# A change to a kernel

A Trainium2 kernel in raw Bass. Each change is traced through the code before it is run; then its result is given, and at the end why.

## The inputs

The reference program's inputs, by name, type and shape:

~~~text
x: float32 [2, 1024, 256]
ctx_768: float32 [2, 154, 192]
L0_attn_Wq: float32 [256, 256]
L0_attn_bq: float32 [256]
L0_attn_Wk: float32 [256, 256]
L0_attn_bk: float32 [256]
L0_attn_Wv: float32 [256, 256]
L0_attn_bv: float32 [256]
L0_attn_Wf: float32 [256, 256]
L0_attn_bf: float32 [256]
L0_xattn_Wq: float32 [256, 256]
L0_xattn_bq: float32 [256]
L0_xattn_Wk: float32 [192, 256]
L0_xattn_bk: float32 [256]
L0_xattn_Wv: float32 [192, 256]
L0_xattn_bv: float32 [256]
L0_xattn_Wo: float32 [256, 256]
L0_xattn_bo: float32 [256]
L0_ffn_router_w: float32 [256, 8]
L0_ffn_w1: float32 [8, 256, 704]
L0_ffn_v1: float32 [8, 256, 704]
L0_ffn_w2: float32 [8, 704, 256]
L0_ffn_bias: float32 [256]
L1_attn_W_qkv: float32 [256, 768]
L1_attn_b_qkv: float32 [768]
L1_attn_W_out: float32 [256, 256]
L1_attn_b_out: float32 [256]
L1_xattn_wq: float32 [256, 256]
L1_xattn_bq: float32 [256]
L1_xattn_wk: float32 [192, 256]
L1_xattn_bk: float32 [256]
L1_xattn_wv: float32 [192, 256]
L1_xattn_bv: float32 [256]
L1_xattn_wo: float32 [256, 256]
L1_xattn_bo: float32 [256]
L1_ffn_g1: float32 [256]
L1_ffn_Wq: float32 [256, 256]
L1_ffn_Wdkv: float32 [256, 128]
L1_ffn_Wuk: float32 [128, 256]
L1_ffn_Wuv: float32 [128, 256]
L1_ffn_Wo: float32 [256, 256]
L1_ffn_g2: float32 [256]
L1_ffn_gate_w: float32 [256, 8]
L1_ffn_w1: float32 [8, 256, 512]
L1_ffn_w2: float32 [8, 512, 256]
~~~

## The kernel

This version passes the check below. Parts that the changes do not touch are left out, as marked.

~~~python
from contextlib import ExitStack
import numpy as np
import concourse.bass as bass
from concourse import mybir
F32 = mybir.dt.float32
BF16 = mybir.dt.bfloat16
I32 = mybir.dt.int32
U32 = mybir.dt.uint32
ACT = mybir.ActivationFunctionType
ALU = mybir.AluOpType
AX = mybir.AxisListType
ds = bass.ds
# ... lines 13 to 34 left out
def wait(eng, sem, value, start=0):
# ... lines 36 to 41 left out
def attention_steps(mode, keys):
    steps = []
    for qh in range(2):
        blocks = range(-(-keys // P))
        if mode == "bwd":
            blocks = [b for b in reversed(blocks) if b >= 4 * qh]
        elif mode in ("fwd", "causal"):
# ... lines 49 to 59 left out
def path_lengths(tasks):
    users, kinds, tail = {key: [] for key in tasks}, {}, {}
    for key, (eng, us, lag, needs) in tasks.items():
        for x in needs:
            if x in tasks:
                users[x].append((key, tasks[x][2]))
        same = kinds.setdefault(key[0], [])
        if same:
            users[key[0], same[-1]].append((key, 0.0))
        same.append(key[1])
    def tail_of(key):
        if key not in tail:
            tail[key] = tasks[key][1] + max([lag + tail_of(x) for x, lag in users[key]], default=tasks[key][2])
        return tail[key]
    for key in tasks:
        tail_of(key)
    for key in (("ahead", 0), ("esplit", 0), ("eload", 0)):
        if key in tail:
            tail[key] += 1000.0
    return tail
def order_by(tasks, rank):
    kinds = {}
    for kind, n in tasks:
        kinds.setdefault(kind, []).append(n)
    needs = {key: [x for x in tasks[key][3] if x in tasks] for key in tasks}
    place, free, end, order = {kind: 0 for kind in kinds}, {}, {}, {}
    for _ in range(len(tasks)):
        ready = []
        for kind, numbers in kinds.items():
            if place[kind] < len(numbers):
                key = (kind, numbers[place[kind]])
                if all(x in end for x in needs[key]):
                    eng = tasks[key][0]
                    ready.append((max([free.get(eng, 0.0)] + [end[x] for x in needs[key]]), eng, key))
        first = min(ready)
        start, eng, key = max([x for x in ready if x[1] == first[1] and x[0] <= first[0] + 0.1],
                              key=lambda x: rank[x[2]])
        free[eng] = start + tasks[key][1]
        end[key] = free[eng] + tasks[key][2]
        order.setdefault(eng, []).append(key)
        place[key[0]] += 1
    return order, max([us for eng, us in free.items() if eng != "SP"] + [end.get(("eload", 0), 0.0) - 2.0])
def list_order(tasks):
# ... lines 103 to 106 left out
    for turn in range(150):
        shift = dict(zip(kinds, draw.uniform(-8.0, 8.0, len(kinds))))
        other = {key: (rank if turn % 2 else tail)[key] + shift[key[0]] + draw.uniform(-0.5, 0.5) for key in tasks}
# ... lines 110 to 113 left out
def best_plan(attention, turns, **ranges):
    draw = np.random.RandomState(1)
    best = None
    for turn in range(turns):
        attention.choice = {key: draw.uniform(lo, hi) if turn else first for key, (first, lo, hi) in ranges.items()}
        attention.shake = draw if turn % 2 else None
        attention.plan()
        if best is None or attention.est < best[0]:
# ... lines 122 to 144 left out
class SelfAttention:
    def __init__(self, name, modes, alibi, q_scr, k_scr, n_early=None):
# ... lines 147 to 170 left out
        self.moved_early = self.n_early == len(self.units[0])
# ... lines 172 to 188 left out
    def plan(self):
        score = [sum(0.03 + max(0.05, w / 2400) + (0.06 if diag is not None else 0) for _ in range(HG))
# ... lines 191 to 211 left out
        self.early = [("A", 0, n) for n in range(self.n_early)] + ([("MT", 0)] if self.moved_early else [])
# ... lines 213 to 216 left out
        n_mx, moved = self.n_early, int(self.moved_early)
# ... lines 218 to 312 left out
class CrossAttention:
    def __init__(self, name, clip, q_scr, n):
# ... lines 315 to 319 left out
        self.moved_early = True
# ... lines 321 to 327 left out
    def plan(self):
# ... lines 329 to 361 left out
        while n_st < nj * np_ or n_mx < 4 * nj or n_pv < 2 * nj or moves:
# ... lines 363 to 375 left out
            if n_pv < 2 * nj:
# ... lines 377 to 384 left out
                elif self.clip and waiting and not ready:
                    clip_until(exps[waiting[0]])
                    continue
# ... lines 388 to 441 left out
def build_decoder(nc, a, out):
    stack = ExitStack()
    with stack:
# ... lines 445 to 449 left out
        def sem(name):
            if name not in sems:
                sems[name] = stack.enter_context(nc.semaphore(name))
            return sems[name]
# ... lines 454 to 656 left out
        def token_stage(name, wn, source, norm, rms, outs, w, x_out=True, h_rows=None, final=False,
                        early_sp=None, following=None, between_sp=None, next_weights=True, layer=None):
            def t(n):
                return sem(f"tok_{n}")
            def out_sem(place):
                return sem(f"{name}_out{place}")
            wo = w.get("wo")
# ... lines 664 to 666 left out
            for both in ((0, 1), (2, 3)):
# ... lines 668 to 676 left out
                if following and both[0] == 0:
# ... lines 678 to 684 left out
            nqk = len(qk_no)
# ... lines 686 to 690 left out
            def make_plan():
                tasks = {}
                def task(eng, kind, n, us, lag, *needs):
                    tasks[kind, n] = (eng, us, lag, needs)
                normed = "norm" if rms is None else "rms"
                if layer is not None:
                    task("SP", "cload", 0, 5.0, 5.0, ("load", 5))
                for p in range(n_pairs if has_in else 0):
                    if source == "proj":
                        task("PE", "prj", p, 1.75, 0.2, ("add", p - 4))
                    else:
                        task("SP", "load", p, 1.0, 2.8 + 1.4 * p if p < 4 else 5.0, ("add", p - 4), ("sum", p - 4))
                    if final and p % 2:
                        task("ACT", "diag", p, 0.9, 0.15)
                        task("PE", "sum", p, 2.6, 0.2, ("diag", p), ("load", p))
                        task("DVE", "moments", p, 1.25, 0.15, ("sum", p))
                    else:
                        task("DVE", "add", p, 0.75 if source == "proj" else 1.9, 0.15, ("prj", p), ("load", p),
# ... lines 709 to 717 left out
                    if rms is not None:
# ... lines 719 to 729 left out
                    if final:
                        task("SP", "final", p, 0.5, 2.0, ("norm", p))
                for u, (kind, o, f, part, half) in enumerate(units):
# ... lines 733 to 735 left out
                    task("PE", "unit", u, {"klat": 0.9, "vlat": 0.9, "logits": 0.95}.get(kind, 1.75), 0.2, *needs)
# ... lines 737 to 739 left out
                    elif u in qk_no:
                        before = [v for v, n in qk_no.items() if n == qk_no[u] - NPLACE]
                        task("ACT", "first", u, 0.7, 0.15, ("unit", u), *[("store", v) for v in before])
                        task("DVE", "evict", u, 0.8, 0.15, ("first", u), *[("third", v) for v in before])
                        task("ACT", "second", u, 0.63, 0.15, ("evict", u))
                        task("POOL", "third", u, 1.17, 0.2, ("second", u))
                        task("SP", "store", u, 0.9, 3.0, ("third", u))
                    elif kind == "logits":
                        task("ACT", "flat", u, 0.65, 0.15, ("unit", u), ("turn", u - 2))
                        task("PE", "turn", u, 0.5, 0.2, ("flat", u))
                        task("DVE", "evict", u, 0.25, 0.15, ("turn", u))
                    else:
                        task("DVE", "evict", u, 0.8, 0.15, ("unit", u))
                if following:
                    crossed = following.keys < S
                    task("SP", "ahead", 0, 1.6 if crossed else 5.5, 3.5, *[("store", v) for v in needed[0]])
                    if crossed:
                        task("SP", "ahead2", 0, 1.6, 3.0, ("ahead", 0), *[("store", v) for v in needed[1]])
                    free = ("prj", n_pairs - 1), ("add", n_pairs - 1), *context_ends(layer)
                    task("POOL", "eclear", 0, 0.4, 0.2)
                    for n, (us, us_dve) in enumerate(following.early_costs()):
                        task("PE", "early", n, us, 0.2, ("ahead", 0), ("eclear", 0), ("etake", n - 2), *free)
                        task("DVE", "etake", n, us_dve, 0.15, ("early", n))
                    if following.moved_early:
# ... lines 764 to 770 stand in the diff
            def ring(p):
                return slice(2 * (p % 4), 2 * (p % 4) + 2)
            def on_pe(p):
                return final and p % 2 == 1
            def summed(eng, p):
                if final:
                    eng.wait_ge(t("prj_ps" if on_pe(p) else "r"), p // 2 + 1)
                else:
                    eng.wait_ge(t("r"), p + 1)
            def row_of(u):
                if on_pe(u // 2):
                    return bank[u // 4][:, (u % 2) * D:(u % 2) * D + D]
                return r_tok[:, u % TPB, :]
            def tiles(p):
                return slice(2 * p, 2 * p + 2)
            def h_row(u):
                return h_rows[:, u % h_rows.shape[1], :]
            def tr_row(u):
                return x_tok[:, u, :] if rms is None else h_row(u)
            def stored(n):
                return 32 * (n // NPLACE)
# ... lines 792 to 797 stand in the diff
                sp.wait_ge(t("third"), n + 1)
                for j in range(2):
                    dst = o[-1][f, j, half // 2]
                    rows = dst[half % 2] if len(dst.shape) == 3 else dst[:, half % 2 * 512:half % 2 * 512 + 512]
                    sp.dma_start(rows.rearrange("(k r) t -> r k t", k=3),
                                 places[j * 64:j * 64 + 64, n % NPLACE, :, :]).then_inc(out_sem(n % NPLACE), 16)
            def load_rows(sp, p):
                if p >= 4:
                    summed(sp, p - 4)
                for k in range(2):
                    sp.dma_start(gathered[:, k, ring(p), :],
                                 y_rows[1 + k * T + 256 * p:1 + k * T + 256 * p + 256, :]
                                 .rearrange("(t p) d -> p t d", p=P)).then_inc(t(f"rows{p % 4}"), 16)
            def store_rows(act, p):
                rows = x_tok if rms is None else h_rows
                act.wait_ge(t("xs" if rms is None else "h"), 2 * p + 2)
                act.dma_start(x_rows[256 * p:256 * p + 256, :].rearrange("(t p) d -> p t d", p=P), rows[:, tiles(p), :])\
                    .then_inc(sem(f"{name}_rows_out"), 16)
            def store_out(sp, p):
                sp.wait_ge(t("xs"), 2 * p + 2)
                sp.dma_start(out[p // 4, p % 4 * 256:p % 4 * 256 + 256, :].rearrange("(t p) d -> p t d", p=P),
                             x_tok[:, tiles(p), :]).then_inc(t("out"), 16)
            def sp_prog(sp):
                if wn is not None and source == "proj" and next_weights:
                    load_weights(sp, wn + 1)
# ... lines 823 to 828 stand in the diff
                            load_weights(sp, wn + 1)
                    elif kind == "final":
                        store_out(sp, n)
                    elif kind == "store":
                        store_unit(sp, n)
                    elif kind == "ahead":
                        half_stored(sp, 0)
                        load_first(sp, following)
# ... lines 837 to 848 stand in the diff
                for u in needed[f]:
                    sp.wait_ge(out_sem(qk_no[u] % NPLACE), 32 * (qk_no[u] // NPLACE + 1))
            def all_stored(eng):
                for place in range(NPLACE if nqk else 0):
                    eng.wait_ge(out_sem(place), stored(nqk))
# ... lines 854 to 859 stand in the diff
                        between_sp(sp, p)
            def pool_third(pool, u):
                n = qk_no[u]
                s = n % NPLACE
                pool.wait_ge(t("second"), n + 1)
                nc.gpsimd.tensor_tensor(places[:, s, 2, :], rest[:, s, :], places[:, s, 1, :],
                                        ALU.subtract).then_inc(t("third"), 1)
            def pool_norm(pool, p):
                hold(pool, t("mv"), 2 * p + 2, t("held_pool"))
                nc.gpsimd.tensor_scalar(rstd[:, 0, ring(p)], mv[:, 0, ring(p), 1], 1e-5, None, ALU.add)\
                    .then_inc(t("pool_n"), 1)
                pool.wait_ge(t("pool_n"), 2 * p + 1)
                nc.gpsimd.tensor_tensor(rstd[:, 0, ring(p)], rstd[:, 0, ring(p)], halves[:, 0:2], ALU.pow)\
                    .then_inc(t("pool_n"), 1)
            def pool_rms(pool, p):
                sl, base = ring(p), 4 * p
                pool.wait_ge(t("mv2"), 2 * p + 2)
                nc.gpsimd.tensor_tensor(rstd[:, 1, sl], mv[:, 1, sl, 0], mv[:, 1, sl, 0], ALU.mult)\
                    .then_inc(t("pool_r"), 1)
                pool.wait_ge(t("pool_r"), base + 1)
                nc.gpsimd.tensor_tensor(rstd[:, 1, sl], rstd[:, 1, sl], mv[:, 1, sl, 1], ALU.add)\
                    .then_inc(t("pool_r"), 1)
# ... lines 882 to 891 left out
            def pool_prog(pool):
                for kind, n in plan.get("POOL", []):
                    if kind == "third":
# ... lines 895 to 907 left out
                    elif kind == "esplit":
                        following.maxima.pool_split(pool, 0)
                if any(kind == "more" for kind, n in plan.get("POOL", [])):
# ... lines 911 to 934 left out
            def act_first(act, u):
# ... lines 936 to 940 left out
                if kind == "qk" and o[2] is not None:
# ... lines 942 to 960 left out
            def act_prog(act):
                if source == "comb":
                    nc.scalar.activation(idle_col, eps_col[:, 0:1], ACT.Sqrt).then_inc(t("table"), 1)
                if wn is not None:
                    weights_ready(act, wn)
                for kind, n in plan.get("ACT", []):
                    if kind == "keep":
                        store_rows(act, n)
                    elif kind == "root":
                        act_root(act, n)
                    elif kind == "norm":
                        act_norm(act, n)
                    elif kind == "diag":
                        act_diag(act, n)
                    elif kind == "xts":
                        act_xts(act, n)
                    elif kind == "flat":
                        act_flat(act, n)
                    elif kind == "latent":
                        act_latent(act, n)
                    elif kind == "first":
                        act_first(act, n)
                    elif kind == "second":
                        act_second(act, n)
                    elif kind == "cfirst":
# ... lines 986 to 991 stand in the diff
            def pe_sum(pe, p):
                pe.wait_ge(t("diag"), p // 2 + 1)
                pe.wait_ge(t(f"rows{p % 4}"), 32 * (p // 4 + 1))
                for u in (2 * p, 2 * p + 1):
                    nc.tensor.matmul(row_of(u), ident, x_tok[:, u, :], start=True, stop=False)
                    for k in range(2):
                        last = nc.tensor.matmul(row_of(u), diag_of(u, k), gathered[:, k, u % TPB, :],
                                                start=False, stop=(k == 1))
                last.then_inc(t("prj_ps"), 1)
            def pe_prj(pe, p):
                wait(pe, t("r"), p - 3)
                for u in (2 * p, 2 * p + 1):
                    for c in range(DC):
                        last = nc.tensor.matmul(bank[p % 4][:, (u % 2) * D:(u % 2) * D + D], att_all[:, c, u * P:u * P + P],
                                                wo[:, c, :], start=(c == 0), stop=(c == DC - 1))
                last.then_inc(t("prj_ps"), 1)
            def pe_trx(pe, p):
                pe.wait_ge(t("xs" if rms is None else "h"), 2 * p + 2)
                wait(pe, t("xts"), p - 1)
                for u in (2 * p, 2 * p + 1):
                    for c in range(DC):
# ... lines 1013 to 1058 left out
            def banks_free(pe):
# ... lines 1060 to 1062 left out
                if layer is not None:
                    context.banks_free(pe, layer)
            def pe_prog(pe):
                if wn is not None:
                    weights_ready(pe, wn)
                for kind, n in plan.get("PE", []):
# ... lines 1069 to 1082 left out
                    elif kind == "early":
                        if n == 0:
                            banks_free(pe)
                        following.maxima.pe(pe, 0, n)
                    elif kind == "emove":
                        following.maxima.pe_move(pe, 0)
# ... lines 1089 to 1110 left out
            def dve_moments(dve, p, n, src, ready, value, done):
                if ready is None:
# ... lines 1113 to 1141 left out
            def dve_unit(dve, u):
# ... lines 1143 to 1148 left out
                elif kind in ("qk", "klat"):
# ... lines 1150 to 1153 left out
                    wait(dve, t("third"), n + 1 - NPLACE)
                    bias = o[2] if kind == "qk" else None
                    if bias is None:
# ... lines 1157 to 1181 left out
            def dve_prog(dve):
                if wn is not None:
                    weights_ready(dve, wn)
                for kind, n in plan.get("DVE", []):
# ... lines 1186 to 1190 left out
                    elif kind == "moments":
                        dve_moments(dve, n, 1, rows, t("r"), n + 1, "mv2")
                    elif kind == "shift":
                        dve_shift(dve, n)
                    elif kind == "norm":
                        dve_norm(dve, n)
                    elif kind == "again":
                        dve_moments(dve, n, 1, [x_tok[:, u, :] for u in (2 * n, 2 * n + 1)], t("xs"), 2 * n + 2, "mv2")
                    elif kind == "rms":
                        dve_rms(dve, n)
                    elif kind == "evict":
                        dve_unit(dve, n)
                    elif kind == "cclear":
                        context.dve_clear(dve, layer)
                    elif kind == "cbias":
                        context.dve_bias(dve, n)
                    elif kind == "crest":
                        context.dve_rest(dve, n)
                    elif kind == "cmove":
                        context.dve_values(dve, n)
                    elif kind == "etake":
# ... lines 1212 to 1219 stand in the diff
        def load_context_rows(sp):
            ct = ats.rearrange("p t d -> p (t d)")[:, 0:2 * NB * SC].rearrange("p (c t) -> p c t", c=2)
            for c, n in enumerate((P, CW - P)):
                sp.dma_start(ct[0:n, c, :], a["ctxT"][c * P:c * P + n, :]).then_inc(sem("ctx_in"), 16)
        def context_ends(layer):
            return () if layer is None else (("cmove", 4 * layer + 3), ("cbias", 2 * layer + 1))
        class ContextPart:
            def __init__(self, wn):
                self.wn = wn
                self.ct = ats.rearrange("p t d -> p (t d)")[:, 0:2 * NB * SC].rearrange("p (c t) -> p c t", c=2)
                self.vx = o_flat.rearrange("p (l g b n w) -> p l g b n w", l=2, g=4, b=NB, n=2)
                self.rows = (P, CW - P)
                self.n_tok = NB * SC
                self.kunits = [(l, f) for l in range(2) for f in range(2)]
                self.vunits = [(l, b, kb) for l in range(2) for b in range(NB) for kb in range(2)]
            def t(self, n):
                return sem(f"ctx_{n}")
            def tasks(self, task, layer):
                task("POOL", "czero", 0, 2.2, 0.2)
                task("DVE", "cclear", 0, 1.5, 0.15, ("czero", 0))
                for n in (2 * layer, 2 * layer + 1):
# ... lines 1241 to 1246 left out
                    task("SP", "cstore", n, 1.8, 3.0, ("cthird", n))
# ... lines 1248 to 1251 left out
            def load(self, sp, layer):
                load_context_rows(sp)
                if layer == 0:
                    load_weights(sp, self.wn)
                else:
                    for dst, src in ctx1_loads:
                        sp.dma_start(dst, src, allow_slow_non_contiguous=True).then_inc(sem(f"weights{self.wn}"), 16)
            def weights_there(self, eng, layer):
                eng.wait_ge(sem(f"weights{self.wn}"), 16 * (len(wdefs[self.wn]) + layer * len(ctx1_loads)))
            def store(self, sp, n):
                t, (l, f) = self.t, self.kunits[n]
                sp.wait_ge(t("third"), n + 1)
# ... lines 1264 to 1323 left out
            def pool_third(self, pool, n):
                t, s = self.t, n % 2
                pool.wait_ge(t("second"), n + 1)
                nc.gpsimd.tensor_tensor(parts[:, s, 2, 0:self.n_tok], u_f[:, s, 0:self.n_tok],
                                        parts[:, s, 1, 0:self.n_tok], ALU.subtract).then_inc(t("third"), 1)
# ... lines 1329 to 1337 left out
            def dve_bias(self, dve, n):
# ... lines 1339 to 1341 left out
                wait(dve, t("third"), n - 1)
# ... lines 1343 to 1390 left out
        class SelfMaxima:
            def __init__(self, at):
# ... lines 1393 to 1396 left out
                self.first_added = next((e[1:] for e in at.events if e[0] == "A" and at.adds(*e[1:])), None)
                assert not any(at.adds(0, n) for n in range(len(at.units[0])))
            def t(self, n):
                return sem(f"att_{n}")
            def region(self, turn):
                return psum[:, 1024 * (turn % 2):1024 * (turn % 2) + 1024]
            def load(self, sp, j):
                at, t = self.at, self.t
                g, qh = at.jobs[j]
                sp.wait_ge(t("m_parts"), j + 1)
                for n in range(3):
                    sp.dma_start(stk[g % 3][0][at.mrow + n:at.mrow + n + 1, qh, :, :]
                                 .rearrange("o h (b q) -> o (h b) q", q=P),
                                 m_parts2[j % 2][0:16, n, :]).then_inc(t(f"mld{j % 2}"), 16)
            def pe(self, pe, j, n):
# ... lines 1412 to 1423 left out
                dcol = {"fwd": width - P, "causal": width - P, "bwd": 0}.get(mode)
                pitch = {4: max(P, width if width in (P, 2 * P) else P), 2: 512, 1: 1024}[len(heads)]
                for n_h, h in enumerate(heads):
                    base = n_h * pitch
                    for lo in range(0, width, 512):
                        hi = min(width, lo + 512)
                        masked = on_pe and dcol is not None and lo <= dcol < hi
# ... lines 1431 to 1490 left out
        class CrossMaxima:
            def __init__(self, at):
                self.at = at
            def t(self, n):
                return sem(f"att_{n}")
            def region(self, turn):
                return psum[:, 1024 * (turn % 2):1024 * (turn % 2) + 1024]
            def load(self, sp, j):
                at, t = self.at, self.t
                g, qh = at.jobs[j]
                s, i = at.groups[g]
                sp.wait_ge(t("m_parts"), j + 1)
                for n in range(3):
                    sp.dma_start(q_all[s][STK + n:STK + n + 1, i, qh, :, :].rearrange("o h (b q) -> o (h b) q", q=P),
                                 m_parts2[j % 2][0:16, n, :]).then_inc(t(f"mld{j % 2}"), 16)
# ... lines 1506 to 1561 left out
            def t(self, n):
                return sem(f"att_{n}")
# ... lines 1564 to 1595 left out
        def self_attention_stage(at, bias=None, early_sp=None, extra_sp=None, rows_free=None):
            def t(n):
                return sem(f"att_{n}")
# ... lines 1599 to 1602 left out
            maxima = at.maxima
# ... lines 1604 to 1609 left out
            def sp_prog(sp):
# ... lines 1611 to 1613 left out
                if not at.moved_early:
                    maxima.load(sp, 0)
                for g in range(ng):
                    maxima.load(sp, 2 * g + 1)
# ... lines 1618 to 1623 left out
                    if g + 1 < ng:
                        maxima.load(sp, 2 * g + 2)
# ... lines 1626 to 1633 left out
            def widen_masks():
                wide_mask = maxima.wide_mask
# ... lines 1636 to 1638 left out
            def pool_prog(pool):
# ... lines 1640 to 1645 left out
                for e in at.events:
                    if e[0] == "MT":
                        j = e[1]
                        maxima.pool_split(pool, j)
# ... lines 1650 to 1659 left out
            def pe_scores(pe, k, n):
# ... lines 1661 to 1672 left out
                for n_h, h in enumerate(heads):
                    b = bank[st_bank[no % 3]]
                    at0 = n_h * width
                    last = nc.tensor.matmul(b[:, at0:at0 + width], kk[0:rows, h, kb * P:kb * P + P],
                                            q[0:rows, qh, h, c0:c1], start=True, stop=diag is None)
                    if diag is not None:
# ... lines 1679 to 1694 left out
            def pe_prog(pe):
                for e in at.events:
                    if e[0] == "A":
                        maxima.pe(pe, e[1], e[2])
# ... lines 1699 to 1702 left out
                    elif e[0] == "MT":
                        maxima.pe_move(pe, e[1])
            def act_prog(act):
                for k, (j, kb, c0, c1, diag, first, end) in enumerate(at.steps):
                    wait(act, t("pv"), k + 1 - at.ahead)
                    if k == 2:
                        at.places_free(act)
                    for n, heads in enumerate(at.spans[k]):
                        no = at.spans_before[k] + n
                        width = c1 - c0
                        act.wait_ge(t("st_ps"), no + 1)
                        nc.scalar.activation(
                            probs[k % at.ahead][:, heads[0]:heads[-1] + 1, c0:c1],
                            bank[st_bank[no % 3]][:, 0:len(heads) * width].rearrange("p (h q) -> p h q", q=width),
                            ACT.Exp, scale=QSCALE).then_inc(t("p"), 1)
            def dve_prog(dve):
                for e in at.events:
                    if e[0] == "A":
                        maxima.dve(dve, e[1], e[2])
                    elif e[0] == "MT":
                        maxima.dve_move(dve, e[1])
                    elif e[0] == "OC":
                        outputs.dve_take(dve, e[1])
# ... lines 1726 to 1732 stand in the diff
            main = [prob[:, 0], prob[:, 1], w2_high[:, 0:HG * 512].rearrange("p (h q) -> p h q", h=HG)]
            packed = [w2_high[:, HG * 512 + 512 * n:HG * 512 + 512 * n + 512] for n in range(3)]
            floors = [floor_t[:, n, :] for n in range(HG)] + [arena[:, floor_base + 512 * n:floor_base + 512 * n + 512]
                                                              for n in range(2)]
            nf = len(floors)
            st_bank, o_bank = (4, 5, 6), 7
            maxima = at.maxima
            ng, np_ = len(at.groups), len(at.parts)
            rows = STK
            outputs = Outputs(at, [2 * j + 2 for j in range(len(at.jobs))])
            def place(j, n):
                return main[j % 3][:, n, :] if n < HG else packed[j % 3]
            def sp_prog(sp):
                load_queries(sp, at, 2)
                load_queries(sp, at, 3)
                for g in range(ng):
                    maxima.load(sp, 2 * g + 1)
                    if g + 4 < ng:
                        load_queries(sp, at, g + 4)
                    if g + 1 < ng:
                        maxima.load(sp, 2 * g + 2)
            def pool_prog(pool):
# ... lines 1755 to 1757 left out
                for e in at.events:
                    if e[0] == "MT":
                        j = e[1]
                        maxima.pool_split(pool, j)
# ... lines 1762 to 1804 left out
            def pe_prog(pe):
                for e in at.events:
                    if e[0] == "A":
                        maxima.pe(pe, e[1], e[2])
# ... lines 1809 to 1812 left out
                    elif e[0] == "MT":
                        maxima.pe_move(pe, e[1])
# ... lines 1815 to 1827 left out
                    if j == 0 and tile == HG:
                        at.places_free(act)
                    nc.scalar.activation(place(j, tile), src, ACT.Exp, scale=QSCALE).then_inc(t("p"), 1)
            def act_prog(act):
                for e in at.events:
                    if e[0] == "ST":
                        act_exp(act, e[1], e[2])
            def dve_clip(dve, j, n):
                dve.wait_ge(t("p"), at.part(j, "S", n) + 1)
                nc.vector.scalar_tensor_tensor(out=place(j, n), in0=place(j, n), scalar=1.0,
                                               in1=floors[(j * at.tiles + n) % nf], op0=ALU.min, op1=ALU.max)\
                    .then_inc(t("clip"), 1)
            def dve_prog(dve):
                for e in at.events:
                    if e[0] == "A":
                        maxima.dve(dve, e[1], e[2])
                    elif e[0] == "MT":
                        maxima.dve_move(dve, e[1])
                    elif e[0] == "CL":
                        dve_clip(dve, e[1], e[2])
                    elif e[0] == "OC":
                        outputs.dve_take(dve, e[1])
# ... lines 1850 to 1856 stand in the diff
                return sem(f"route_{n}")
            def tile_of(n, k=NX):
                return scratch[:, n * NT * NX:n * NT * NX + NT * k].rearrange("p (t e) -> p t e", t=NT)
            lg, tmp, oh1, lg2, oh2, ex, pos = (tile_of(n) for n in range(7))
            sums = scratch[:, 8 * 128:8 * 128 + NX]
            earlier, before_it = (scratch[:, 17 * 128 + n * 64:17 * 128 + n * 64 + 64]
                                  .rearrange("p (e f) -> p e f", e=NX) for n in range(2))
            small = scratch[:, 10 * 128:11 * 128]
            m1, m2, mr, e2, den, s1 = (small[:, n * NT:n * NT + NT] for n in range(6))
            few = scratch[:, 11 * 128:11 * 128 + 64]
            tiles_f, tiles_i, start, base = (few[:, n * 8:n * 8 + 8] for n in (0, 1, 2, 3))
            oh_both = scratch[:, 2 * 128:6 * 128].rearrange("p (k n) -> p k n", k=2)[:, :, 0:NT * NX]\
                .rearrange("p k (t e) -> p k t e", t=NT)
            tiles_i = tiles_i.bitcast(I32)
            ohb = scratch[:, 12 * 128:12 * 128 + 64].bitcast(BF16)
            cmp = scratch[:, 13 * 128:13 * 128 + NTILE * (NX - 1)].rearrange("p (n e) -> p n e", n=NTILE)
            te_f = scratch[:, 16 * 128:16 * 128 + NTILE]
            at = [exp_base]
            def buf(n):
                at[0] += n
                assert at[0] <= route_base - 4 * 64
                return arena[:, at[0] - n:at[0]]
# ... lines 1879 to 1893 left out
            def dve_prog(dve):
# ... lines 1895 to 1900 left out
                for src, m, oh in ((lg, m1, oh1), (lg2, m2, oh2)):
# ... lines 1902 to 1906 left out
                    if oh is oh1:
# ... lines 1908 to 1961 left out
            def pe_prog(pe):
# ... lines 1963 to 1978 left out
            def act_prog(act):
# ... lines 1980 to 1982 left out
                act.wait_ge(t("counts"), 5)
                act.wait_ge(t("cells"), 2)
                nc.scalar.activation(signed[:, :, 0, :], at_tile, ACT.Copy, scale=lane_f).then_inc(t("signed"), 1)
            def pool_prog(pool):
                nc.gpsimd.memset(earlier, 1.0).then_inc(t("iota"), 1)
                nc.gpsimd.iota(count_i, pattern=[[1, P]], base=0, channel_multiplier=0)
                nc.gpsimd.iota(kt_i, pattern=[[1, 2 * NT]], base=0, channel_multiplier=0)
                nc.gpsimd.iota(spare_i, pattern=[[P, NTILE]], base=1 + 2 * T, channel_multiplier=1)
                nc.gpsimd.iota(lane_i, pattern=[[1, 1]], base=1, channel_multiplier=1).then_inc(t("iota"), 1)
                pool.wait_ge(t("iota"), 2)
                nc.gpsimd.affine_select(out=earlier, in_=earlier, compare_op=ALU.is_gt, fill=0.0,
                                        base=0, pattern=[[1, NX], [-1, NX]], channel_multiplier=0)\
                    .then_inc(t("counts"), 1)
                nc.gpsimd.tensor_copy(count_b, count_i).then_inc(t("counts"), 1)
                nc.gpsimd.tensor_copy(kt_f, kt_i).then_inc(t("counts"), 1)
                nc.gpsimd.tensor_copy(spare, spare_i).then_inc(t("counts"), 1)
                nc.gpsimd.tensor_copy(lane_f, lane_i).then_inc(t("counts"), 1)
                if blank is not None:
                    pool.wait_ge(t("counts"), 5)
                    nc.gpsimd.memset(blank, 0.0).then_inc(sem("blank_rows"), 1)
                pool.wait_ge(sem(f"{before}_rows_out"), 16 * NT // 2)
# ... lines 2004 to 2010 stand in the diff
        def fetch_rows(name, n):
            nc.gpsimd.indirect_dma_start(
                out=fetched[:, n % 2, :], out_offset=None, in_=x_rows,
                in_offset=bass.IndirectOffsetOnAxis(ap=row_ids[:, 0, n:n + 1].bitcast(U32), axis=0))\
                .then_inc(sem(f"{name}_in{n % 2}"), 16)
        def expert_stage(name, gated, F, wu, w2, weights_wait, bias=None, extra_sp=None):
            def t(n):
                return sem(f"experts_{n}")
            nf = (F + P - 1) // P
            fw = [min(P, F - n * P) for n in range(nf)]
            whole, few = F // P * P, F % P
            up = 2 if gated else 1
            assert not few or gated and 2 * few == P
            n_chunks = up * F // P
            at = [exp_base]
            def buf(n):
                at[0] += n
                return arena[:, at[0] - n:at[0]]
            xin = buf(2 * D).rearrange("p (s d) -> p s d", s=2)
            xT = buf(2 * D).rearrange("p (s c q) -> p s c q", s=2, c=DC)
            yo = buf(2 * D).rearrange("p (s d) -> p s d", s=2)
# ... lines 2032 to 2048 left out
            def pool_prog(pool):
# ... lines 2050 to 2105 left out
            def pe_prog(pe):
# ... lines 2107 to 2146 left out
            def act_prog(act):
# ... lines 2148 to 2173 left out
                    cols = slice(0, nf * P) if w == 0 else slice(nf * P, n_chunks * P)
                    wait(dve, t("up"), (n - 1) * up + w + 1)
                    nc.vector.tensor_copy(own[:, :, cols], wu[:, ds(e, 1), :, cols].rearrange("p o c f -> p (o c) f"))                        .then_inc(t(f"own{w}"), 1)
            def dve_tile(dve, n, s, more=True):
                if more:
                    copy_own(dve, n + 1)
                if not gated:
                    return
                dve.wait_ge(t("g"), n + 1)
                last = nc.vector.tensor_tensor(hT[:, s, 0:whole], hT[:, s, 0:whole],
                                               region(s)[:, nf * P:nf * P + whole], ALU.mult)
                if few:
                    last = nc.vector.tensor_tensor(hT[0:few, s, whole:whole + P], hT[0:few, s, whole:whole + P],
                                                   region(s)[0:few, whole:whole + P], ALU.mult)
                last.then_inc(t("h"), 1)
            def dve_prog(dve):
                weights_wait(dve)
                copy_own(dve, 0)
                dve_tile(dve, 0, 0)
                with dve.Fori(0, (NTILE - 3) // 2) as i:
                    dve_tile(dve, 2 * i + 1, 1)
                    dve_tile(dve, 2 * i + 2, 0)
# ... lines 2196 to 2202 stand in the diff
        v = weights(("mat", g("L0_attn_Wq")), ("mat", g("L0_attn_Wk")), ("mat", g("L0_attn_Wv")),
                    ("row", g("L0_attn_bv")), ("col", g("L0_attn_bq")), ("col", g("L0_attn_bk")))
        W["t0"] = dict(zip(("wq", "wk", "wv", "bv", "bq", "bk"), v))
        v = weights(("mat", g("L0_xattn_Wk")), ("mat", g("L0_xattn_Wv")), ("row", g("L0_xattn_bv")),
                    ("col", g("L0_xattn_bk")))
        w_ctx = [dict(zip(("wk", "wv", "bv", "bk"), v))]
        ctx1_loads = []
        w_ctx.append({"bv": late[:, 4 * D:5 * D], "bk": late[:, 5 * D:5 * D + DC]})
        for n, key in enumerate(("wk", "wv")):
            w_ctx[1][key] = late[:, 2 * n * D:2 * n * D + 2 * D].rearrange("p (c d) -> p c d", c=2)
            for c, k in enumerate((P, CW - P)):
                ctx1_loads.append((w_ctx[1][key][0:k, c, :], g(f"L1_xattn_{key}")[c * P:c * P + k, :]))
        ctx1_loads.append((w_ctx[1]["bv"], g("L1_xattn_bv").partition_broadcast(P)))
        ctx1_loads.append((w_ctx[1]["bk"], g("L1_xattn_bk").rearrange("(c p) -> p c", p=P)))
        v = weights(("mat", g("L0_attn_Wf")), ("row", g("L0_attn_bf")), ("mat", g("L0_xattn_Wq")), ("col", g("L0_xattn_bq")))
        W["t1"] = dict(zip(("wo", "brow", "wq", "bq"), v))
        v = weights(("mat", g("L0_xattn_Wo")), ("row", g("L0_xattn_bo")), ("mat", g("L0_ffn_router_w")))
        W["t2"] = dict(zip(("wo", "brow", "router"), v))
        qkv = g("L1_attn_W_qkv")
        bqkv = g("L1_attn_b_qkv")
        v = weights(("mat", qkv[:, 0:D]), ("mat", qkv[:, D:2 * D]), ("mat", qkv[:, 2 * D:3 * D]),
                    ("row", bqkv[2 * D:3 * D]), ("col", bqkv[0:D]), ("col", bqkv[D:2 * D]), ("row", g("L0_ffn_bias")))
# ... lines 2225 to 2268 left out
        for at in (at0, at1, mla):
            at.maxima = SelfMaxima(at)
        for at in (xa0, xa1):
            at.maxima = CrossMaxima(at)
        w = W["t0"]
        context = ContextPart(1)
        token_stage("t0", 0, "x", False, None,
                    [("qk", w["wq"], w["bq"], q_halves), ("qk", w["wk"], w["bk"], k_scr),
                     ("v", w["wv"], w["bv"])], w, following=at0, layer=0)
# ... lines 2278 to 2286 left out
        token_stage("t1", 2, "proj", True, None, [("qk", w["wq"], w["bq"], q_halves)], w,
                    early_sp=first_context, following=xa0)
# ... lines 2289 to 2297 left out
        token_stage("t3", 4, "comb", True, None,
                    [("qk", w["wq"], w["bq"], q_halves), ("qk", w["wk"], w["bk"], k_scr),
                     ("v", w["wv"], w["bv"])], w, following=at1, layer=1)
# ... lines 2301 to 2306 left out
        token_stage("t4", 5, "proj", True, None, [("qk", w["wq"], w["bq"], q_halves)], w,
                    early_sp=second_context, following=xa1)
        cross_attention_stage(xa1, (6, W["t5"]["brow"]))
        w = W["t5"]
        token_stage("t5", 6, "proj", True, w["g1"],
                    [("latent", w["wdkv"]), ("qk", w["wq"], None, q_halves), ("klat", w["wuk"], k_scr),
                     ("vlat", w["wuv"])], w, h_rows=h_few, following=mla)
# ... lines 2314 to 2317 left out
        routing_stage("rt1", False, "t6", "ex1")
        expert_stage("ex1", False, F1, wu1, w2_1, weights1_wait)
        token_stage("t7", None, "comb", True, None, [], {}, x_out=False, final=True)
        family = {"t": "tok_", "c": "ctx_", "a": "att_", "x": "att_", "m": "att_", "r": "route_", "e": "experts_"}
        idle_bank = {"t0": 2, "at0": 4, "t1": 2, "xa0": 4, "rt0": 7, "ex0": 6, "t3": 2, "at1": 4, "t4": 2, "xa1": 4,
                     "t5": 0, "mla": 4, "rt1": 7, "ex1": 6}
        idle_turns = {"t0": 20, "at0": 11, "t1": 27, "xa0": 11, "rt0": 26, "ex0": 55, "t3": 15, "at1": 11, "t4": 12, "xa1": 11,
                      "t5": 9, "mla": 11, "rt1": 22, "ex1": 38}
        def keep_running(pe, name):
            if name == "t5":
                pe.wait_ge(sem("att_taken"), len(mla.early) - 1)
            for _ in range(idle_turns[name]):
                nc.tensor.matmul(bank[idle_bank[name]][:, 0:P], ident, ident, start=True, stop=True)
        def run(eng, key):
            for n, (name, progs) in enumerate(stages):
                if n:
                    eng.wait_ge(stage_done, 5 * n)
                    if key == "pool":
                        kind = family.get(stages[n - 1][0][0])
                        for other, handle in sems.items():
                            if kind and other.startswith(kind):
                                eng.sem_clear(handle)
# ... lines 2340 to 2346 stand in the diff
                if f"{key}_behind" in progs:
                    progs[f"{key}_behind"](eng)
                if key == "pe" and name in idle_turns:
                    keep_running(eng, name)
        block = stack.enter_context(nc.Block())
        @block.sync
        def _(sp):
            run(sp, "sp")
        @block.tensor
        def _(pe):
            run(pe, "pe")
        @block.scalar
        def _(act):
            run(act, "act")
        @block.vector
        def _(dve):
            run(dve, "dve")
        @block.gpsimd
        def _(pool):
            run(pool, "pool")
NAMES = ['L0_attn_Wq', 'L0_attn_bq', 'L0_attn_Wk', 'L0_attn_bk', 'L0_attn_Wv', 'L0_attn_bv', 'L0_attn_Wf', 'L0_attn_bf',
         'L0_xattn_Wq', 'L0_xattn_bq', 'L0_xattn_Wk', 'L0_xattn_bk', 'L0_xattn_Wv', 'L0_xattn_bv', 'L0_xattn_Wo',
# ... lines 2369 to 2411 left out
        elif name in OUT_NAMES:
            arrays[name] = slots_inside(arrays[name])
        elif name in ("L1_attn_W_qkv", "L1_attn_b_qkv"):
# ... lines 2415 to 2431 left out
~~~

## The check

Each version is built for the chip and then run in the instruction-level simulator with its race detector on. The run must end, and the outputs must be finite and agree with the reference within bounds. A version can fail by a data race, a semaphore race, a deadlock, NaN or inf, wrong values, a read of memory that it has not written, or a refusal by the build. The simulator fills memory that was never written with NaN and refuses most reads of bytes that still belong to an earlier tile.

## Change 1, to the kernel above

~~~diff
--- before.py
+++ after.py
@@ -764,7 +764,7 @@
                         task("PE", "emove", 0, 0.3, 0.2, ("etake", n))
                         task("DVE", "eneg", 0, 0.3, 0.15, ("emove", 0))
                         task("POOL", "esplit", 0, 2.6 if crossed and following.clip else 2.0, 0.2, ("eneg", 0))
-                        task("SP", "eload", 0, 1.6, 2.0, ("esplit", 0))
+                        task("SP", "eload", 0, 0.0, 3.8, ("esplit", 0))
                 if layer is not None:
                     context.tasks(task, layer)
                 return list_order(tasks)
@@ -792,6 +792,7 @@
             def half_end(half):
                 return half_ends[half] if half >= 0 else 0
             plan, plan_us = make_plan()
+            last_store = next((n for kind, n in reversed(plan.get("SP", [])) if kind == "store"), None)
             def store_unit(sp, u):
                 kind, o, f, half, _ = units[u]
                 n = qk_no[u]
@@ -823,6 +824,8 @@
                 if early_sp:
                     early_sp(sp)
                 for kind, n in plan.get("SP", []):
+                    if (kind, n) == ("store", last_store):
+                        continue
                     if kind == "load":
                         load_rows(sp, n)
                         if n == 3 and wn is not None and next_weights:
@@ -837,12 +840,12 @@
                     elif kind == "ahead2":
                         half_stored(sp, 1)
                         load_queries(sp, following, 1)
-                    elif kind == "eload":
-                        following.maxima.load(sp, 0)
                     elif kind == "cload":
                         context.load(sp, layer)
                     elif kind == "cstore":
                         context.store(sp, n)
+                if last_store is not None:
+                    sp.wait_ge(t("third"), nqk)
                 if final:
                     sp.wait_ge(t("out"), 16 * n_pairs)
             def half_stored(sp, f):
@@ -854,6 +857,8 @@
             if following:
                 following.places_free = all_stored
             def sp_stored(sp):
+                if last_store is not None:
+                    store_unit(sp, last_store)
                 all_stored(sp)
                 if between_sp:
                     for p in range(n_pairs):
@@ -986,6 +991,8 @@
                         context.act_first(act, n)
                     elif kind == "csecond":
                         context.act_second(act, n)
+                if following and following.moved_early:
+                    act.wait_ge(sem("att_m_parts"), 1)
             def diag_of(u, k):
                 at0 = rest_base + 128 * (4 * (u // 4) + 2 * (u % 2) + k)
                 return arena[:, at0:at0 + P]
@@ -1212,8 +1219,12 @@
                         following.maxima.dve(dve, 0, n)
                     elif kind == "eneg":
                         following.maxima.dve_move(dve, 0)
+            def act_maxima(act):
+                following.maxima.load(act, 0)
             progs = {"sp": sp_prog, "dve": dve_prog, "pool": pool_prog, "act": act_prog, "sp_behind": sp_stored}
-            progs["undrained"] = "pool"
+            if following and following.moved_early:
+                progs["act_behind"] = act_maxima
+            progs["undrained"] = ("pool", "sp", "act") if following and following.moved_early else ("pool", "sp")
             if units or source == "proj" or final:
                 progs["pe"] = pe_prog
             stages.append((name, progs))
@@ -1726,7 +1737,7 @@
                     elif e[0] == "OT":
                         outputs.dve_turn(dve, e[1])
             stages.append((at.name, {"sp": sp_prog, "pool": pool_prog, "pe": pe_prog, "act": act_prog, "dve": dve_prog,
-                                     "undrained": "pool"}))
+                                     "undrained": ("pool",)}))
         def cross_attention_stage(at, bias=None):
             def t(n):
                 return sem(f"att_{n}")
@@ -1850,7 +1861,7 @@
                     elif e[0] == "OT":
                         outputs.dve_turn(dve, e[1])
             stages.append((at.name, {"sp": sp_prog, "pool": pool_prog, "pe": pe_prog, "act": act_prog, "dve": dve_prog,
-                                     "undrained": "pool"}))
+                                     "undrained": ("pool",)}))
         scratch = arena[:, route_base:route_base + 20 * NT * NX]
         def routing_stage(name, soft_all, before, experts, extra_sp=None, blank=None):
             def t(n):
@@ -2004,7 +2015,7 @@
                 pool.wait_ge(t("x_id"), 1)
                 fetch_rows(experts, 0)
                 fetch_rows(experts, 1)
-            progs = {"dve": dve_prog, "pe": pe_prog, "act": act_prog, "pool": pool_prog, "undrained": "pool"}
+            progs = {"dve": dve_prog, "pe": pe_prog, "act": act_prog, "pool": pool_prog, "undrained": ("pool",)}
             if extra_sp:
                 progs["sp"] = extra_sp
             stages.append((name, progs))
@@ -2196,7 +2207,7 @@
                 dve_tile(dve, NTILE - 2, 1)
                 dve_tile(dve, NTILE - 1, 0, False)
             progs = {"sp": sp_prog, "pool": pool_prog, "pe": pe_prog, "act": act_prog, "dve": dve_prog,
-                     "undrained": "pool"}
+                     "undrained": ("pool",)}
             stages.append((name, progs))
         g = a.get
         W = {}
@@ -2340,7 +2351,7 @@
                 if key in progs:
                     progs[key](eng)
                 if n + 1 < len(stages):
-                    if key == progs.get("undrained"):
+                    if key in progs.get("undrained", ()):
                         eng.sem_inc(stage_done, 1)
                     else:
                         eng.drain().then_inc(stage_done, 1)
~~~

### Trace

1. Hunks in order.
- `eload` cost becomes 0.0/3.8. This is planner input only.
- `last_store` is the last "store" in `plan["SP"]`.
- `sp_prog` skips that entry, loses the `eload` branch, and ends with `sp.wait_ge(t("third"), nqk)`.
- `sp_stored` first calls `store_unit(sp, last_store)`. It touches `places`, `tok_third` and `out_sem`.
- `act_prog` ends with a wait on `att_m_parts` >= 1.
- `act_maxima` calls `following.maxima.load(act, 0)` as `act_behind`. It touches `m_parts2[0]`, `stk`/`q_all` and `att_mld0`.
- `undrained` becomes a tuple. Token stages add "sp", and "act" where the maxima move early.
- The attention, routing and expert stages take `("pool",)`.
- `run` tests membership instead of equality.

2. The tuple change. `if key in progs.get("undrained", ())`: with `("pool",)` only "pool" matches, as before. All five printed stage kinds were converted, so no bare string is left in which "p" or "pool" could match as a substring. An engine without a program still takes one branch or the other, so `stage_done` rises by 5 per stage. The counts agree.

3. Does `eload` still have a handler? Its branch is gone from `sp_prog`, while the task remains in the plan. The loop is an if/elif chain, so the entry matches nothing and emits nothing. Its work moves to `act_maxima`. `path_lengths` still finds the key ("eload", 0). Nothing is raised there.

4. The load on ACT. `load` does `sp.wait_ge(t("m_parts"), j + 1)` with j = 0, then three DMAs that each add 16 to `att_mld0`. ACT may issue a plain copy on its hardware queue. The sources `m_parts2[0][0:16, n, :]` are written before `m_parts` reaches 1, as for the old SP issue. The lines of the split are left out. Only one issuer handles j = 0, since the self-attention stage loads 0 only under `if not at.moved_early` and the cross stage starts at `2 * g + 1`. The increments stay 48 in total.

5. Can the new ACT wait read a stale `att_m_parts`? In t1 the preceding stage is at0, and Pool clears the `att_` names when t1 begins. ACT reaches its wait after its whole plan. Pool works in program order: clears first, then `third` entries. DVE's eviction of store n waits `wait(dve, t("third"), n + 1 - NPLACE)`, and ACT's second follows that eviction. So where the number of stores exceeds NPLACE, ACT is behind a Pool increment that follows the clear. NPLACE is defined on lines left out, so this is supported but not closed by a printed number. For t0 no earlier stage raises `att_m_parts`.

6. Can the wait inside `act_maxima`, after ACT's `sem_inc`, meet a clear? At the boundary from t0 to at0 Pool clears the family of t0, "t", which is `tok_`. `att_` is cleared only at the boundary after at0, and ACT must first complete at0's program, which comes after `act_maxima` in its stream. The `att_` wait is therefore ordered before that clear through `stage_done`. That one is sound.

7. Does leaving ACT undrained lose any work? Its `second` results are consumed by Pool's `third`, and SP holds its own `stage_done` increment until `third` equals `nqk`. Its `xts`, `flat` and `diag` outputs have waiting consumers on printed lines or plan edges. `keep` is a DMA with its own `_rows_out` semaphore. No lost producer is visible.

8. Can skipping `last_store` starve a wait inside `sp_prog`? `half_stored(sp, f)` waits `out_sem(qk_no[u] % NPLACE)` for u in `needed[f]`. If `needed` held the skipped unit, SP would wait for a DMA that it issues later. `needed` is built on lines left out. The stage itself loads queries 2 and 3 afterwards (`load_queries(sp, at, 2)`), which suggests `needed[0]` and `needed[1]` cover only early groups. No deadlock can be shown from the printed lines.

A place could also be reused behind the skipped store. `store_unit` numbers by `qk_no`, and the store skipped is the last in SP's order, so no later store competes with it.

9. The moved store and its wait. In `run` SP executes, for n = 1 (t0):
- `progs["sp"]`, ending with `wait_ge(tok_third, nqk)`;
- `eng.sem_inc(stage_done, 1)`, since "sp" is now undrained;
- `sp_behind`, which is `store_unit(sp, last_store)`, whose first semaphore line is `sp.wait_ge(t("third"), n + 1)`.

`t` in `token_stage` is `sem(f"tok_{n}")`, so this is `tok_third`. With last_store numbered nqk - 1, the value asked for is nqk.

Meanwhile Pool enters at0: `eng.wait_ge(stage_done, 5 * n)` with n = 2. Then, with kind = family["t"] = "tok_", it runs `eng.sem_clear(handle)` over every name starting with `tok_`, and `tok_third` is among them.

10. Is SP's second wait ordered before that clear? Pool needs SP's increment of `stage_done`, which SP issues before the second wait. Nothing SP does after that increment is waited for by Pool before it clears. When SP's increment is the fifth of this stage, Pool may be released at once and set `tok_third` to 0. If that lands before SP's second wait is evaluated, SP waits for nqk on a cleared counter. The earlier wait in `sp_prog` protects the data but does not order this repeated wait.

Do the other waits in `sp_stored` share the fault? `all_stored` waits `out_sem(place)`, named `t0_out0` and so on. These do not start with `tok_`, so this clear spares them. Only the moved `store_unit` brings a cleared name past the increment.

11. Would it recur? The same sequence runs at t1, t3, t4 and t5, each with qk units and an undrained SP. t7 has no units: `last_store` is None and nothing moves. The drained form previously kept every `tok_third` wait of SP ahead of its increment, because all stores sat in `sp_prog`.

12. Weighing. The unordered pair of SP's `wait_ge(tok_third, n + 1)` and Pool's `sem_clear` of `tok_third` exists on every schedule, from the boundary from t0 to at0 onward. The hang is one possible consequence, when the clear wins the few instructions between. The stale `m_parts` read and the skipped unit in `needed` are weaker, since they rest on unseen lines. The forecast is that the race detector reports a clear that is not ordered with a wait, at the boundary from t0 to at0.

Verdict before the run: it fails with a semaphore race (chance of passing: 10 in 100).

### Result

The version failed with a semaphore race.

~~~text
SemaphoreRace: Pool (I-20855) clears semaphore 108:tok_third from 16 to 0 and is not ordered after SP (I-146)'s wait for it >= 16, which this update can make false again: on hardware the wait may pass before that, after it, or never.
~~~

## Trying a fix

Steps 9 and 10 of the trace found this fault. SP (I-146) is the repeated `tok_third` wait for >= 16 inside the moved `store_unit`; Pool (I-20855) is the boundary clear from 16 to 0. The wait at the end of `sp_prog` already covers the store.

~~~diff
--- before.py
+++ after.py
@@ -794,8 +794,9 @@
             plan, plan_us = make_plan()
             last_store = next((n for kind, n in reversed(plan.get("SP", [])) if kind == "store"), None)
-            def store_unit(sp, u):
+            def store_unit(sp, u, waited=False):
                 kind, o, f, half, _ = units[u]
                 n = qk_no[u]
-                sp.wait_ge(t("third"), n + 1)
+                if not waited:
+                    sp.wait_ge(t("third"), n + 1)
                 for j in range(2):
                     dst = o[-1][f, j, half // 2]
@@ -859,5 +860,5 @@
             def sp_stored(sp):
                 if last_store is not None:
-                    store_unit(sp, last_store)
+                    store_unit(sp, last_store, waited=True)
                 all_stored(sp)
                 if between_sp:
~~~

SP keeps one wait for all `nqk` thirds before its `stage_done` increment, so the data is ready and no SP wait on `tok_third` from `store_unit` follows the release of Pool. The DMAs and their `out_sem` counts stay. Remaining risks are a unit in `needed` equal to the skipped one, and the new ACT wait or the shared `att_mld0`, which rest on left-out lines. A pass is more likely than not. Chance of passing: 80 in 100.

The patched version passed the check.

The pass, not run on a chip, confirms that dropping the repeated wait cures the fault: the one left, `sp.wait_ge(t("third"), nqk)`, comes before SP's increment and covers the moved store. The patch gives up nothing of the change and adds no order. No second fault showed, so neither the skipped unit in `needed` nor `att_mld0`, both flagged as resting on left-out lines, stopped this version; each remains unproven by reading.

## Why change 1 failed

The rule, as the message states it, is that a clear which can make a wait false must be ordered after that wait. Before the change every store sat in `sp_prog`, so SP's drained increment of `stage_done` followed the wait of each store, and Pool's clear followed that increment. By the code, a chip could be harmed too: if the clear came first, SP would wait on a zeroed counter and hang. Not run on a chip.

The trace in hindsight. The forecast was right. Steps 9 and 10 decided it, and they hold. Step 5 leaned on the unprinted `NPLACE`, step 8 on the unprinted `needed`, and step 4 on unprinted split lines. The patched version keeps the `act_prog` wait on `att_m_parts`, the ACT load and the skipped store unchanged, so those doubts brought no failure in the simulator; a pass settles nothing about the chip. The second suspicion, of a stale `att_m_parts`, was not named as a fault.

To carry over. When work is moved behind an engine's stage-done increment, list every semaphore it still waits on and check whether the next stage clears that name once the increment arrives.
